# A change to a kernel

A Trainium2 kernel in raw Bass. Each change is traced through the code before it is run; then its result is given, and at the end why.

## The inputs

The reference program's inputs, by name, type and shape:

~~~text
x: float32 [32, 128, 128]
cond_1024: float32 [32, 128]
ctx_1024: float32 [32, 77, 128]
mask_BxS_bf0: bool [32, 128]
mask_BxS2_bf0: bool [32, 77]
L0_xcond_q_mu: float32 [1, 1, 128]
L0_xcond_q_logsig: float32 [1, 1, 128]
L0_xcond_lnkv_g: float32 [128]
L0_xcond_lnkv_b: float32 [128]
L0_xcond_lnq_g: float32 [128]
L0_xcond_lnq_b: float32 [128]
L0_xcond_lnm_g: float32 [128]
L0_xcond_lnm_b: float32 [128]
L0_xcond_lnp_g: float32 [128]
L0_xcond_lnp_b: float32 [128]
L0_xcond_wk: float32 [128, 128]
L0_xcond_bk: float32 [128]
L0_xcond_wv: float32 [128, 128]
L0_xcond_bv: float32 [128]
L0_xcond_wq: float32 [128, 128]
L0_xcond_bq: float32 [128]
L0_xcond_wu: float32 [128, 128]
L0_xcond_bu: float32 [128]
L0_xcond_w1: float32 [128, 128]
L0_xcond_b1: float32 [128]
L0_xcond_w2: float32 [128, 128]
L0_xcond_b2: float32 [128]
L0_ffn_Wq: float32 [128, 256]
L0_ffn_bq: float32 [256]
L0_ffn_bn_gamma: float32 [32]
L0_ffn_bn_beta: float32 [32]
L0_ffn_sub_key0: float32 [32, 16]
L0_ffn_sub_key1: float32 [32, 16]
L0_ffn_expert_down: float32 [128, 128]
L0_ffn_expert_up: float32 [128, 128]
L1_xcond_attn1_wq: float32 [128, 1024]
L1_xcond_attn1_wk: float32 [128, 1024]
L1_xcond_attn1_wv: float32 [128, 1024]
L1_xcond_attn1_wo: float32 [1024, 128]
L1_xcond_attn1_bo: float32 [128]
L1_xcond_attn2_wq: float32 [128, 1024]
L1_xcond_attn2_wk: float32 [128, 1024]
L1_xcond_attn2_wv: float32 [128, 1024]
L1_xcond_attn2_wo: float32 [1024, 128]
L1_xcond_attn2_bo: float32 [128]
L1_xcond_ff_w1: float32 [128, 1024]
L1_xcond_ff_b1: float32 [1024]
L1_xcond_ff_w2: float32 [512, 128]
L1_xcond_ff_b2: float32 [128]
L1_xcond_norm1_w: float32 [128, 256]
L1_xcond_norm1_b: float32 [256]
L1_xcond_norm2_w: float32 [128, 256]
L1_xcond_norm2_b: float32 [256]
L1_xcond_norm3_w: float32 [128, 256]
L1_xcond_norm3_b: float32 [256]
L1_ffn_W_qkv: float32 [128, 384]
L1_ffn_b_qkv: float32 [384]
L1_ffn_W_gate: float32 [128, 8]
L1_ffn_b_gate: float32 [8]
L1_ffn_W_experts: float32 [8, 128, 128]
L1_ffn_b_experts: float32 [8, 128]
L2_xcond_W: float32 [128, 128]
L2_xcond_kernel: float32 [256, 384]
L2_xcond_recurrent_kernel: float32 [128, 384]
L2_xcond_bias: float32 [384]
L2_ffn_gate_w: float32 [128, 8]
L2_ffn_gate_b: float32 [8]
L2_ffn_w1: float32 [8, 128, 512]
L2_ffn_b1: float32 [8, 512]
L2_ffn_w2: float32 [8, 512, 128]
L2_ffn_b2: float32 [8, 128]
L3_xcond_n1_w: float32 [6, 256, 128]
L3_xcond_n1_b: float32 [6, 256]
L3_xcond_n2_w: float32 [6, 256, 128]
L3_xcond_n2_b: float32 [6, 256]
L3_xcond_n3_w: float32 [6, 256, 128]
L3_xcond_n3_b: float32 [6, 256]
L3_xcond_qkv_w: float32 [6, 384, 128]
L3_xcond_so_w: float32 [6, 128, 128]
L3_xcond_cq_w: float32 [6, 128, 128]
L3_xcond_ck_w: float32 [6, 128, 128]
L3_xcond_cv_w: float32 [6, 128, 128]
L3_xcond_co_w: float32 [6, 128, 128]
L3_xcond_f1_w: float32 [6, 512, 128]
L3_xcond_f1_b: float32 [6, 512]
L3_xcond_f2_w: float32 [6, 128, 512]
L3_xcond_f2_b: float32 [6, 128]
L3_ffn_W_fc: float32 [512, 128]
L3_ffn_ln_w: float32 [512]
L3_ffn_ln_b: float32 [512]
L3_ffn_W_proj: float32 [128, 512]
~~~

## The kernel

This version passes the check below. Parts that the changes do not touch are left out, as marked.

~~~python
from contextlib import ExitStack
import numpy as np
import concourse.bass as bass
from concourse import mybir
SECTIONS = "ACDEFGHI"
F32 = mybir.dt.float32
U8 = mybir.dt.uint8
BF16 = mybir.dt.bfloat16
F16 = mybir.dt.float16
ALU = mybir.AluOpType
ACT = mybir.ActivationFunctionType
AX = mybir.AxisListType
B = 32
S = 128
D = 128
CL = 77
U = 4
NG = B // U
UC = U * CL
NH = 16
HD = D // NH
HL = 8
QUAD = 4
ROWS = QUAD * HD
NU = U * NH // HL
# ... lines 26 to 31 left out
SIGNALS = [
    "loaded", "loaded_q", "stored", "vector_step", "scalar_step", "pool_step",
    "var_ready", "rstd_ready", "z_ready", "zT_done", "xnT_ready",
    "scores_done", "shifted", "exp_done", "turned", "pT_ready", "pv_done", "o_normed",
# ... lines 36 to 39 left out
    "peaks_turned", "half_peaked", "shift_ready", "again_done", "o_read", "o_flipped",
    "peaks_ready", "low_ready", "masked_a", "masked_v", "saved", "table_ready", "outer_ready", "cand_ready",
# ... lines 42 to 44 left out
        self.eng, self.sem, self.n = eng, sem, 0
# ... lines 46 to 49 left out
def build(nc, dram, out):
    with ExitStack() as ctx:
        def sb(name, shape, dt=F32, scope=ctx):
            return scope.enter_context(nc.sbuf_tensor(name, shape, dt))
        sem = {name: ctx.enter_context(nc.semaphore(name)) for name in SIGNALS}
        numbers = sorted(s.num for s in sem.values())
# ... lines 56 to 81 left out
        ones_b = sb("ones_b", [128, 128], BF16)
        ident_b = sb("ident_b", [128, 128], BF16)
        own_row = sb("own_row", [128, QUAD])
        peak = sb("peak", [128, NH])
        peak_parts = sb("peak_parts", [128, 128], BF16)
        shift = sb("shift", [128, QUAD, S], BF16)
        den = sb("den", [128, NH])
        oT = sb("oT", [128, QUAD * S])
        bias_raw = sb("bias_raw", [3, EXPERTS * D])
        bias_part = sb("bias_part", [3, 2, EXPERTS * D], BF16)
        ps = ctx.enter_context(nc.psum_tensor("ps", [128, 8, 512], F32))
        def per(bank, n=D):
            return ps[:, bank, 0:U * n].rearrange("p (u d) -> p u d", u=U)
        def ln_vector(dve, step, r, src, dst=None, rows=128, n=U):
            dst = dst or (lambda u: zn[0:rows, u, 0:D])
            for u in range(n):
                last = nc.vector.bn_stats(stats[0:rows, u, :], src(u))
            step(last)
            for u in range(n):
                last = nc.vector.bn_aggr(mv[0:rows, u, :], stats[0:rows, u, :])
            step(last)
            nc.vector.tensor_scalar(veps[0:rows, 0:n], mv[0:rows, 0:n, 1], LN_EPS, None, ALU.add).then_inc(sem["var_ready"], 1)
            dve.wait_ge(sem["rstd_ready"], r + 1)
            for u in range(n):
                last = nc.vector.tensor_scalar(dst(u), src(u), mv[0:rows, u, 0:1], rstd[0:rows, u:u + 1],
                                               ALU.subtract, ALU.mult)
            return last
        def ln_pool(pool, r, rows=128, n=U):
            pool.wait_ge(sem["var_ready"], r + 1)
            nc.gpsimd.tensor_tensor(rstd[0:rows, 0:n], veps[0:rows, 0:n], neghalf[0:rows, 0:n],
                                    ALU.pow).then_inc(sem["rstd_ready"], 1)
        def turn_rows(pe, r, bank=0, rows=128):
            pe.wait_ge(sem["z_ready"], r + 1)
            for u in range(U):
                last = nc.tensor.transpose(ps[:, bank, u * rows:(u + 1) * rows], zn[0:rows, u, 0:D],
                                           ident[0:rows, 0:rows])
# ... lines 118 to 121 left out
        def attn_tensor(pe, a, keys, q_of, k_of, v_of):
            def scores(n):
                u, half = n // 2, n % 2
                if n >= 2:
                    pe.wait_ge(sem["shifted"], NU * a + n - 1)
                for i in range(HL):
                    last = nc.tensor.matmul(ps[:, SCORE + 2 * half + i % 2, (i // 2) * S:(i // 2) * S + keys],
                                            q_of(HL * half + i, u), k_of(HL * half + i, u), start=True, stop=True)
                last.then_inc(sem["scores_done"], 1)
            def turn(n):
                N = NU * a + n
                pe.wait_ge(sem["exp_done"], N + 1)
                if N >= 1:
                    pe.wait_ge(sem["pT_ready"], 2 * N)
# ... lines 136 to 140 left out
            def values(n):
                N, u, half = NU * a + n, n // 2, n % 2
                pe.wait_ge(sem["pT_ready"], 2 * N + 2)
                if N >= 1:
                    pe.wait_ge(sem["o_normed"], N)
                for i in range(HL):
                    last = nc.tensor.matmul(ps[:, OUT + i // 4, (i % 4) * S:(i % 4 + 1) * S], pT[0:keys, n % 2, i, :],
                                            v_of(HL * half + head_at(i), u), start=True, stop=True)
                last.then_inc(sem["pv_done"], 1)
            scores(0)
            scores(1)
            for n in range(NU):
# ... lines 153 to 155 left out
                values(n)
        def attn_vector(dve, step, a, keys, o_of):
            def shift(n):
                N, half = NU * a + n, n % 2
                view = ps[:, SCORE + 2 * half:SCORE + 2 * half + 2, :].rearrange(
                    "p b (s k) -> p (b s) k", s=4)[:, :, 0:keys]
                dve.wait_ge(sem["scores_done"], N + 1)
                m = mx[:, n % 2, :]
                step(nc.vector.tensor_reduce(m, view, AX.X, ALU.max))
                if N >= 2:
                    dve.wait_ge(sem["turned"], 2 * N - 2)
# ... lines 167 to 169 left out
            def norm(n):
                N, u, half = NU * a + n, n // 2, n % 2
                dve.wait_ge(sem["pv_done"], N + 1)
                p = ps[:, OUT:OUT + 2, :].rearrange("p b (h d) -> p b h d", d=S)
                r = rec[:, n % 2, :].rearrange("p (b h) -> p b h", b=2)
                step(nc.vector.reciprocal(r, p[:, :, :, WIDE]))
                nc.vector.tensor_tensor(
                    o_of(u)[:, HL * half * WIDE:HL * (half + 1) * WIDE].rearrange("p (h b d) -> p b h d", b=2, d=WIDE),
                    p[:, :, :, 0:WIDE], r.unsqueeze(3).broadcast_to([128, 2, HL // 2, WIDE]),
                    ALU.mult).then_inc(sem["o_normed"], 1)
            shift(0)
            for n in range(NU):
                if n + 1 < NU:
                    shift(n + 1)
                norm(n)
        def attn_scalar(act, a, keys, scale):
            def exponential(n):
                act.wait_ge(sem["shifted"], NU * a + n + 1)
                nc.scalar.activation(e[:, n % 2, 0:HL * keys], e[:, n % 2, 0:HL * keys], ACT.Exp,
                                     scale=scale).then_inc(sem["exp_done"], 1)
            for n in range(NU):
                N = NU * a + n
                exponential(n)
                if N >= 2:
                    act.wait_ge(sem["pv_done"], N - 1)
                for b in range(2):
                    act.wait_ge(sem["turned"], 2 * N + b + 1)
                    nc.scalar.activation(pT[0:keys, n % 2, 4 * b:4 * b + 4, :],
                                         ps[0:keys, TURN + b, :].rearrange("p (h s) -> p h s", h=4),
                                         ACT.Copy).then_inc(sem["pT_ready"], 1)
        HP = HD + 1
        def mask_keys(eng, src, km, blocks, at):
            for m in range(QUAD):
                if eng == "vector" and m < 2:
                    nc.vector.tensor_scalar(km[:, m, at], src[:, at], blocks[:, m:m + 1], None, ALU.mult).then_inc(sem["masked_v"], 1)
                if eng == "scalar" and m >= 2:
                    nc.scalar.activation(km[:, m, at], src[:, at], ACT.Copy, scale=blocks[:, m:m + 1]).then_inc(sem["masked_a"], 1)
# ... lines 207 to 213 stand in the diff
                nc.tensor.matmul(ps[:, bank, 0:2 * S].rearrange("p (s k) -> p s k", s=2), ones_b[:],
                                 ones_b[:].unsqueeze(1).broadcast_to([128, 2, S]), start=True, stop=True, skip_group_check=True)
        def small_tensor(pe, first, units, keys, q_of, km_of, vt_of, low_of, ready, ready_values, meanwhile=None, area_free=None):
            rows = lambda r: slice(ROWS * r, ROWS * (r + 1))
            def scores(u):
                N = first + u
                ready(u)
# ... lines 221 to 227 stand in the diff
                        nc.tensor.matmul(view(r), ones_b[ROWS * r:ROWS * r + 1, :],
                                         low_of(u)[ROWS * r:ROWS * r + 1, :].unsqueeze(1).broadcast_to([1, QUAD, keys]),
                                         start=True, stop=False, skip_group_check=True)
                for r in range(QUAD):
                    last = nc.tensor.matmul(view(r), q_of(u)[rows(r), :], km_of(u)[rows(r), :, :],
                                            start=(low_of is None), stop=True, skip_group_check=True)
                last.then_inc(sem["scores_done"], 1)
            def turn_peaks(u):
                pe.wait_ge(sem["peaks_ready"], first + u + 1)
# ... lines 237 to 259 stand in the diff
                N = first + u
                if half == 0:
                    ready_values(u)
                pe.wait_ge(sem["exp_done"], 2 * N + half + 1)
                if half == 0 and N >= 1:
                    pe.wait_ge(sem["o_normed"], N)
                for c in range(2):
                    r = 2 * half + c
                    for s in range(QUAD):
                        last = nc.tensor.matmul(ps[PAD_COLS * s:PAD_COLS * (s + 1), FLAT, r * S:(r + 1) * S], vt_of(u)[0:keys, QUAD * r + s, :],
                                                e[0:keys, half, (QUAD * c + s) * S:(QUAD * c + s + 1) * S], start=True, stop=True,
                                                skip_group_check=True)
                last.then_inc(sem["pv_done"], 1)
            def flip(u):
                pe.wait_ge(sem["o_read"], first + u + 1)
                for r in range(QUAD):
                    last = nc.tensor.transpose(ps[:, FLAT, r * S:(r + 1) * S], oT[:, r * S:(r + 1) * S], ident[:, :])
                last.then_inc(sem["o_flipped"], 1)
            scores(0)
            keep_clock(12, FLAT)
            for u in range(units):
                turn_peaks(u)
# ... lines 282 to 295 stand in the diff
            flip(units - 1)
        def small_vector(dve, step, first, units, keys, o_of, meanwhile=None):
            by_group = lambda t: t.rearrange("p (r s) -> p r s", s=QUAD)
            parts = peak_parts[:].rearrange("p (r k) -> p r k", k=ROWS)
            def peaks(u):
                dve.wait_ge(sem["scores_done"], first + u + 1)
                for half in range(2):
                    view = ps[:, 2 * half:2 * half + 2, :].rearrange("p b (s k) -> p (b s) k", s=QUAD)[:, :, 0:keys]
                    last = nc.vector.tensor_reduce(peak[:, HL * half:HL * (half + 1)], view, AX.X, ALU.max, negate=True)
                    if half == 0:
                        last.then_inc(sem["half_peaked"], 1)
                step(last)
            def split_peaks(u):
                step(nc.vector.tensor_copy(parts[:, :, 0:QUAD], by_group(peak[:])))
                nc.vector.tensor_tensor(parts[:, :, QUAD:2 * QUAD], by_group(peak[:]), parts[:, :, 0:QUAD],
                                        ALU.subtract).then_inc(sem["peaks_ready"], 1)
            def spread_peaks(u):
                dve.wait_ge(sem["peaks_turned"], first + u + 1)
                nc.vector.tensor_tensor(shift[:], ps[:, PEAKS, 0:S].unsqueeze(1).broadcast_to([128, QUAD, S]),
                                        own_row[:].unsqueeze(2).broadcast_to([128, QUAD, S]), ALU.mult).then_inc(sem["shift_ready"], 1)
            def norm(u):
                dve.wait_ge(sem["o_flipped"], first + u + 1)
                p = ps[:, FLAT, :].rearrange("p (h d) -> p h d", d=PAD_COLS)
                step(nc.vector.reciprocal(den[:], p[:, :, HD]))
                nc.vector.tensor_tensor(o_of(u).rearrange("p (h d) -> p h d", d=HD), p[:, :, 0:HD],
# ... lines 321 to 331 stand in the diff
                meanwhile(units)
            norm(units - 1)
# ... lines 334 to 340 stand in the diff
                                     bias=low(u) if low else 0.0).then_inc(sem["exp_done"], 1)
            def flatten(u):
                N = first + u
                act.wait_ge(sem["pv_done"], 2 * N + 2)
                if N >= 1:
                    act.wait_ge(sem["o_flipped"], N)
                nc.scalar.activation(oT[:], ps[:, FLAT, :], ACT.Copy).then_inc(sem["o_read"], 1)
# ... lines 348 to 360 stand in the diff
            n = wide.shape[1]
            raw, hi, mid, at = bias_raw[:, 0:n], bias_part[:, 0, 0:n], bias_part[:, 1, 0:n], wide[0:3, :]
            step(nc.vector.memset(wide, 0.0))
            if src is not None:
                step(nc.vector.tensor_copy(raw, src))
            step(nc.vector.tensor_copy(hi, raw))
            step(nc.vector.tensor_tensor(raw, raw, hi, ALU.subtract))
            step(nc.vector.tensor_copy(mid, raw))
            step(nc.vector.tensor_tensor(raw, raw, mid, ALU.subtract))
# ... lines 370 to 372 left out
        def lay_bias(out, wide):
            nc.tensor.matmul(out, ones_b[:], wide, start=True, stop=False, skip_group_check=True)
        def for_each(wide, n=D):
            return wide.unsqueeze(1).broadcast_to([128, U, n])
        def split(step, src, part, rest_):
            step(nc.vector.tensor_copy(part(0), src))
            nc.vector.tensor_tensor(rest_, src, part(0), ALU.subtract)
            step(nc.vector.tensor_tensor(part(1), src, part(0), ALU.subtract))
            return nc.vector.tensor_tensor(part(2), rest_, part(1), ALU.subtract)
        with nc.Block() as block:
# ... lines 383 to 391 left out
            def _(dve):
                nc.vector.memset(ones[:], 1.0)
                nc.vector.memset(neghalf[:], -0.5)
                nc.vector.memset(ones_b[:], 1.0)
# ... lines 396 to 417 left out
        def stage_slots():
            with ExitStack() as st:
# ... lines 420 to 430 left out
                def each(name, shape, first=None):
                    return [first or sb(f"A_{name}0", shape, scope=st), sb(f"A_{name}1", shape, scope=st)]
# ... lines 433 to 481 left out
                def bank(j, k):
                    return 4 * j + k
                with nc.Fori(0, NG // 2) as g2:
                    with nc.Block() as block:
                        @block.vector
                        def _(dve):
# ... lines 488 to 492 left out
                            def ln(r, src, rows=128, signal=None):
                                for j in range(2):
                                    for u in range(U):
                                        last = nc.vector.bn_stats(statss[j][0:rows, u, :], src(j, u))
                                step(last)
                                for j in range(2):
                                    for u in range(U):
                                        last = nc.vector.bn_aggr(mvs[j][0:rows, u, :], statss[j][0:rows, u, :])
                                step(last)
                                for j in range(2):
                                    nc.vector.tensor_scalar(vepss[j][0:rows], mvs[j][0:rows, :, 1], LN_EPS, None, ALU.add).then_inc(sem["var_ready"], 1)
                                for j in range(2):
                                    dve.wait_ge(sem["rstd_ready"], at(r, j))
                                    for u in range(U):
                                        last = nc.vector.tensor_scalar(zns[j][0:rows, u, 0:D], src(j, u), mvs[j][0:rows, u, 0:1],
                                                                       rstds[j][0:rows, u:u + 1], ALU.subtract, ALU.mult)
# ... lines 509 to 515 left out
                            ln(0, lambda j, u: ctx_tm[:, g2 * (2 * U) + j * U + u, :], rows=CL, signal="z_ready")
# ... lines 517 to 523 left out
                            for it in range(3):
# ... lines 525 to 531 left out
                                for j in range(2):
                                    ar, attn = ars[j], attns[j]
                                    dve.wait_ge(sem["exp_done"], at(it, j))
# ... lines 535 to 565 left out
                        def _(pool):
                            for r in range(12):
                                rows = CL if r == 0 else 128
                                for j in range(2):
                                    pool.wait_ge(sem["var_ready"], at(r, j))
                                    nc.gpsimd.tensor_tensor(rstds[j][0:rows], vepss[j][0:rows], neghalf[0:rows, 0:U],
                                                            ALU.pow).then_inc(sem["rstd_ready"], 1)
                        @block.scalar
                        def _(act):
# ... lines 575 to 584 left out
                            for it in range(3):
# ... lines 586 to 591 left out
                                for j in range(2):
                                    act.wait_ge(sem["shifted"], at(it, j))
                                    nc.scalar.activation(attns[j][:], attns[j][:], ACT.Exp, scale=float(D) ** 0.5).then_inc(sem["exp_done"], 1)
                                for j in range(2):
                                    act.wait_ge(sem["o_turned"], at(it, j))
# ... lines 597 to 604 left out
                        def _(pe):
                            def turn(k, rows=128):
                                for j in range(2):
                                    pe.wait_ge(sem["z_ready"], at(k, j))
                                    for u in range(U):
                                        last = nc.tensor.transpose(ps[:, bank(j, 0), u * rows:(u + 1) * rows], zns[j][0:rows, u, 0:D],
                                                                   ident[0:rows, 0:rows])
                                    last.then_inc(sem["zT_done"], 1)
                            def through(j, src, m, bias):
                                lay_bias(per(bank(j, 1)), for_each(bias[:]))
                                for u in range(U):
                                    last = nc.tensor.matmul(per(bank(j, 1))[:, u, :], src[:, u * S:(u + 1) * S], w[m][:], start=False,
                                                            stop=(u == U - 1), skip_group_check=True)
                                return last
                            turn(0, rows=CL)
# ... lines 620 to 649 left out
                                    last.then_inc(sem["o_turned"], 1)
                                for j in range(2):
                                    pe.wait_ge(sem["oT_ready"], at(it, j))
# ... lines 653 to 669 left out
        def stage_product_keys():
            QH, KEYS, HALF, TOP, E = 8, 32, 16, 4, D
# ... lines 672 to 675 left out
            with ExitStack() as st:
# ... lines 677 to 794 left out
                with nc.Fori(0, NG) as g:
                    with nc.Block() as block:
                        @block.vector
                        def _(dve):
                            step = Steps(dve, sem["vector_step"])
                            ln_vector(dve, step, 0, lambda u: x_all[:, g * U + u, :]).then_inc(sem["z_ready"], 1)
                            def select(u):
# ... lines 802 to 816 left out
                                dve.wait_ge(sem["exp_done"], u + 1)
# ... lines 818 to 824 left out
                                first = ex[:, b].rearrange("p (h a) k -> p h a k", a=2)[:, :, 0, 4:KEYS]
                                nc.vector.tensor_reduce(tail[:, b:b + 1], first, AX.XY, ALU.add)
# ... lines 827 to 861 left out
                        def _(act):
# ... lines 863 to 866 left out
                            for u in range(U):
# ... lines 868 to 873 left out
                                nc.scalar.activation(ex[:, b], cand[:, b, :, 0:KEYS], ACT.Exp).then_inc(sem["exp_done"], 1)
                            act.wait_ge(sem["o_turned"], 1)
                            nc.scalar.activation(yT[:], ps[:, 5, :], ACT.Copy).then_inc(sem["oT_ready"], 1)
                        @block.tensor
                        def _(pe):
# ... lines 879 to 883 left out
                            for u in range(U):
# ... lines 885 to 889 left out
                                nc.tensor.matmul(ps[:, b, :], z_u, wkey[:], start=False, stop=True, skip_group_check=True)
                                lay_bias(ps[:, 2 + b, 0:NQ], bqw[:])
                                nc.tensor.matmul(ps[:, 2 + b, 0:NQ], z_u, wq[:], start=False, stop=True,
                                                 skip_group_check=True).then_inc(sem["scores_done"], 1)
# ... lines 894 to 896 left out
                            last.then_inc(sem["o_turned"], 1)
                            pe.wait_ge(sem["oT_ready"], 1)
# ... lines 899 to 920 left out
        def stage_block():
            W, INNER, NB = D // 2, NH * D // 2, NH // 2
            with ExitStack() as st:
# ... lines 924 to 984 left out
                with nc.Fori(0, NG) as g:
                    with nc.Block() as block:
# ... lines 987 to 1049 left out
                        def empty_turned(eng, k0, odd):
                            for c in range(odd, 2 * U, 2):
                                u, half = c // 2, c % 2
# ... lines 1053 to 1135 left out
        def stage_attn_experts():
            with ExitStack() as st:
# ... lines 1138 to 1177 left out
                with nc.Fori(0, NG) as g:
                    with nc.Block() as block:
                        @block.tensor
                        def _(pe):
# ... lines 1182 to 1187 left out
                            for u in range(U):
                                last = nc.tensor.matmul(per(7)[:, u, :], xnT[:, u * S:(u + 1) * S], wqkv[:, 2 * D:3 * D], start=False,
                                                        stop=(u == U - 1), skip_group_check=True)
                            last.then_inc(sem["v_done"], 1)
                            lay_bias(per(TURN, EXPERTS), for_each(bg[:], EXPERTS))
                            for u in range(U):
                                last = nc.tensor.matmul(per(TURN, EXPERTS)[:, u, :], xnT[:, u * S:(u + 1) * S], wg[:], start=False,
                                                        stop=(u == U - 1), skip_group_check=True)
                            last.then_inc(sem["gate_done"], 1)
                            for u in range(U):
                                if u >= 2:
                                    pe.wait_ge(sem["expert_ready"], u - 1)
                                for c in range(2):
                                    bank = 2 * (u % 2) + c
                                    lay_bias(ps[:, bank, :], be[:, c * 512:(c + 1) * 512])
                                    last = nc.tensor.matmul(ps[:, bank, :], xnT[:, u * S:(u + 1) * S], we[:, c * 512:(c + 1) * 512], start=False,
                                                            stop=True, skip_group_check=True)
# ... lines 1205 to 1207 left out
                            def ready(u):
                                if u % 2 == 0:
                                    pe.wait_ge(sem["masked_v"], u + 2)
                                    pe.wait_ge(sem["masked_a"], u + 2)
# ... lines 1212 to 1257 left out
        def stage_gru():
            CH, CB = 2, B // 2
            RUN = 16
            with ExitStack() as st:
# ... lines 1262 to 1292 left out
                def parts(step, made, src, part, rest_):
                    step(nc.vector.tensor_tensor(part(0), made[0], made[1], made[2]))
                    nc.vector.tensor_tensor(rest_, src, part(0), ALU.subtract)
                    step(nc.vector.tensor_tensor(part(1), src, part(0), ALU.subtract))
                    return nc.vector.tensor_tensor(part(2), rest_, part(1), ALU.subtract)
# ... lines 1298 to 1343 left out
                with nc.Fori(0, S // RUN) as n:
                    with nc.Block() as block:
# ... lines 1346 to 1351 left out
                        def _(pe):
                            def score(t, c):
# ... lines 1354 to 1356 left out
                                for j in range(CB):
                                    b = CB * c + j
                                    for i in range(3):
                                        last = nc.tensor.matmul(ps[:, 4 * c, 3 * j:3 * j + 3 - i], encW[:, i, b, :], hp[:, b, 0:3 - i],
                                                                start=(i == 0), stop=(i == 2), skip_group_check=True)
                                last.then_inc(sem["scores_done"], 1)
                            def of_token(t, c):
# ... lines 1364 to 1366 left out
                                for i in range(3):
                                    for a, b in PRODUCTS:
                                        nc.tensor.matmul(gate(i), gate_p["x"][:, a, i * D:(i + 1) * D], xloc[:, b, t, mine(c)],
                                                         start=(i == 0 and a + b == 0), stop=False, skip_group_check=True)
                            def of_state(t, c):
                                gate = lambda i: ps[:, gate_bank(t, c), i * CB:(i + 1) * CB]
                                for i in range(3):
                                    for a, b in PRODUCTS:
                                        nc.tensor.matmul(gate(i if i < 2 else 3), gate_p["h"][:, a, i * D:(i + 1) * D], hp[:, mine(c), b],
                                                         start=False, stop=(i == 2 and a == 2), skip_group_check=True)
# ... lines 1377 to 1379 left out
                            def turn_weights(t, c):
                                pe.wait_ge(sem["exp_done"], CH * t + c + 1)
                                nc.tensor.transpose(ps[0:CL, 4 * c + 1, 128:128 + CB], ex[:, c, :], ident[0:CB, 0:CB]).then_inc(sem["o_turned"], 1)
                            def attend(t, c):
                                pe.wait_ge(sem["pT_ready"], CH * t + c + 1)
                                nc.tensor.matmul(ps[:, attended_bank(t, c), 128:128 + 2 * CB], ones16[0:CL, :], eT[:, c].rearrange("p j i -> p (j i)"),
                                                 start=True, stop=True, skip_group_check=True)
                                for j in range(CB):
                                    for i in range(3):
                                        m = 2 if i < 2 else 1
                                        last = nc.tensor.matmul(ps[:, attended_bank(t, c), 2 * j:2 * j + m], ctxp[:, i, CB * c + j, :], eT[:, c, j, 0:m],
                                                                start=(i == 0), stop=(i == 2), skip_group_check=True)
                                last.then_inc(sem["pv_done"], 1)
                            def late(t, c):
                                pe.wait_ge(sem["o_normed"], CH * t + c + 1)
                                for i in range(3):
                                    for a, b in PRODUCTS:
                                        last = nc.tensor.matmul(ps[:, gate_bank(t, c), i * CB:(i + 1) * CB], gate_p["c"][:, a, i * D:(i + 1) * D], cvp[:, c, :, b],
                                                                start=False, stop=(a == 2), skip_group_check=True)
# ... lines 1399 to 1402 left out
                            for t in range(RUN):
                                for part in (score, turn_scores):
                                    for c in range(CH):
                                        part(t, c)
# ... lines 1407 to 1409 left out
                                for part in (attend, late):
                                    for c in range(CH):
                                        part(t, c)
# ... lines 1413 to 1416 left out
                        def _(dve):
# ... lines 1418 to 1428 left out
                                dve.wait_ge(sem["o_turned"], CH * t + c + 1)
# ... lines 1430 to 1458 left out
                            for t in range(RUN):
                                for part in (scores, maximum, turned, attended):
                                    for c in range(CH):
                                        part(t, c)
# ... lines 1463 to 1469 left out
                        def _(act):
                            def exponentials(t, c):
                                act.wait_ge(sem["cand_ready"], CH * t + c + 1)
                                nc.scalar.activation(ex[:, c, :], ps[0:CB, 4 * c + 1, 0:CL], ACT.Exp, bias=nm[:, c:c + 1]).then_inc(sem["exp_done"], 1)
# ... lines 1474 to 1503 left out
        def stage_moe():
            with ExitStack() as st:
# ... lines 1506 to 1534 left out
                with nc.Fori(0, NG) as g:
                    with nc.Block() as block:
                        @block.tensor
                        def _(pe):
# ... lines 1539 to 1541 left out
                            for u in range(U):
                                last = nc.tensor.matmul(per(TURN, EXPERTS)[:, u, :], xnT[:, u * S:(u + 1) * S], wg[:], start=False,
                                                        stop=(u == U - 1), skip_group_check=True)
# ... lines 1545 to 1550 left out
                            for x in range(EXPERTS):
# ... lines 1552 to 1557 left out
                                for u in range(U):
                                    for c in range(4):
                                        last = nc.tensor.matmul(per(OUT + x % 2)[:, u, :], hid[:, x % 2, c, u * S:(u + 1) * S], w2[:, x, c, :],
                                                                start=False, stop=(c == 3), skip_group_check=True)
# ... lines 1562 to 1604 left out
        def stage_layers():
            with ExitStack() as st:
# ... lines 1607 to 1621 left out
                heads = sb("H_heads", [D, QUAD], scope=st)
# ... lines 1623 to 1625 left out
                km = sb("H_km", [D, 2, QUAD, U * S], scope=st)
# ... lines 1627 to 1720 left out
                with nc.Fori(0, LAYERS) as l:
                    with nc.Block() as block:
                        PAIRS = B // 2
# ... lines 1724 to 1745 left out
                        def _(pe):
# ... lines 1747 to 1760 left out
                            def outputs(a, p, part, m):
                                if part == 0:
                                    pe.wait_ge(sem["o_normed"], B * a + 2 * p + 2)
                                    if PAIRS * a + p:
                                        pe.wait_ge(sem["mix_added"], PAIRS * a + p)
                                    for k in range(2):
                                        last = nc.tensor.transpose(ps[:, PEAKS, AREA.start + k * S:AREA.start + (k + 1) * S],
                                                                   o8[:, (2 * p + k) % U, :], ident[:])
                                    last.then_inc(sem["o_turned"], 1)
                                else:
                                    pe.wait_ge(sem["oT_ready"], PAIRS * a + p + 1)
                                    for k in range(2):
                                        last = nc.tensor.matmul(ps[:, PEAKS, AREA.start + k * D:AREA.start + (k + 1) * D],
                                                                o8T[:, p % 2, k * S:(k + 1) * S], w[m][:], start=True, stop=True)
                                    last.then_inc(sem["mix_done"], 1)
                            def during(a, m):
                                def pieces(u):
                                    if u == B:
                                        outputs(a, PAIRS - 2, 0, m)
                                    elif u % 2 == 0 and u >= 4:
                                        outputs(a, (u - 4) // 2, 0, m)
                                    elif u >= 5:
                                        outputs(a, (u - 5) // 2, 1, m)
                                return pieces
                            def area_free(a):
                                def waits(u):
                                    if u % 2 == 0 and u >= 6:
                                        pe.wait_ge(sem["mix_added"], PAIRS * a + (u - 6) // 2 + 1)
                                    elif u % 2 and u >= 5:
                                        pe.wait_ge(sem["oT_ready"], PAIRS * a + (u - 5) // 2 + 1)
                                return waits
                            def attend(a, keys, low, m):
# ... lines 1793 to 1800 stand in the diff
                                        pe.wait_ge(sem["xnT_ready"], NG * (a + 1))
                                        pe.wait_ge(sem["v_read"], NG * (a + 1))
                                def ready_values(u):
                                    if u % U == 0:
                                        pe.wait_ge(sem["spread"], NG * a + u // U + 1)
                                small_tensor(pe, B * a, B, keys, lambda u: qr[:, u * S:(u + 1) * S],
                                             lambda u: km[:, (u // U) % 2, :, (u % U) * keys:(u % U + 1) * keys],
                                             lambda u: vt[:, (u // U) % 2, u % U], lambda u: low[:, u * keys:(u + 1) * keys],
                                             ready, ready_values, during(a, m), area_free(a))
# ... lines 1810 to 1830 left out
                            outputs(SELF, PAIRS - 2, 1, "so_w")
                            turn(CROSS, 0)
                            outputs(SELF, PAIRS - 1, 0, "so_w")
                            for g in range(NG):
                                mine = ctxT[:, g * UC:(g + 1) * UC]
                                project(CROSS, g, 1, "ck_w", "cks_w", mine)
                                if g == 0:
                                    outputs(SELF, PAIRS - 1, 1, "so_w")
# ... lines 1839 to 1844 left out
                                for u in range(U):
                                    last = nc.tensor.matmul(per(FLAT)[0:CL, u, :], mine[:, u * CL:(u + 1) * CL], w["cv_w"][:], start=True, stop=True)
                                last.then_inc(sem["v_done"], 1)
                            pe.wait_ge(sem["mix_added"], PAIRS)
                            attend(CROSS, CL, low_c, "co_w")
                            outputs(CROSS, PAIRS - 2, 1, "co_w")
                            turn(FEED, 0)
                            outputs(CROSS, PAIRS - 1, 0, "co_w")
                            turn(FEED, 1)
                            outputs(CROSS, PAIRS - 1, 1, "co_w")
# ... lines 1855 to 1861 left out
                            for g in range(NG):
# ... lines 1863 to 1869 left out
                                if g == 1:
                                    pe.wait_ge(sem["mix_added"], 2 * PAIRS)
                                lay_bias(per(6 + g % 2), for_each(f2b[:]))
                                for c in range(4):
                                    for u in range(U):
                                        last = nc.tensor.matmul(per(6 + g % 2)[:, u, :], hid[:, g % 2, c, u * S:(u + 1) * S], f2[:, c, :], start=False,
                                                                stop=(c == 3), skip_group_check=True)
                                last.then_inc(sem["ffn_done"], 1)
                        @block.scalar
                        def _(act):
# ... lines 1880 to 1883 left out
                                    last = nc.scalar.activation(xnT2[g % 2][:, u * S:(u + 1) * S], ps[:, 4 + g % 2, u * S:(u + 1) * S], ACT.Identity,
                                                                bias=gb[:, r, 1, b:b + 1], scale=gb[:, r, 0, b:b + 1])
                                last.then_inc(sem["xnT_ready"], 1)
                            def take_out(a, p):
                                act.wait_ge(sem["o_turned"], PAIRS * a + p + 1)
                                nc.scalar.activation(o8T[:, p % 2, :], ps[:, PEAKS, AREA], ACT.Copy).then_inc(sem["oT_ready"], 1)
                            def take_rows(r, g):
                                act.wait_ge(sem["v_done"], NG * r + g + 1)
                                n, bank = (S, 6 + g % 2) if r == SELF else (CL, FLAT)
# ... lines 1893 to 1909 stand in the diff
                            for g in range(NG):
                                if g + 1 < NG:
                                    affine(SELF, g + 1)
                                take_rows(SELF, g)
                                if g == 2:
                                    mask(SELF, 0, 2)
                                    mask(SELF, 0, 3)
                            small_scalar(act, 0, B, S, lambda u: lowT_s[:, u:u + 1], during(SELF))
                            affine(CROSS, 0)
                            take_out(SELF, PAIRS - 1)
                            for g in range(NG):
# ... lines 1921 to 1923 left out
                                if g == 2:
                                    mask(CROSS, 0, 2)
                                    mask(CROSS, 0, 3)
                            small_scalar(act, B, B, CL, lambda u: lowT_c[:, u:u + 1], during(CROSS))
                            affine(FEED, 0)
                            take_out(CROSS, PAIRS - 1)
# ... lines 1930 to 1939 left out
                        def _(dve):
# ... lines 1941 to 1951 left out
                            def mask(a, g):
                                n = tokens(a, 1)[1]
                                dve.wait_ge(sem["table_ready"], job(a, g, 1) + 1)
                                for m in range(2):
                                    nc.vector.tensor_scalar(km[:, g % 2, m, 0:n], rotated(a, 1, g), heads[:, m:m + 1], None,
                                                            ALU.mult).then_inc(sem["masked_v"], 1)
# ... lines 1958 to 1965 left out
                            def add_outputs(a, p):
                                dve.wait_ge(sem["mix_done"], PAIRS * a + p + 1)
                                at = slice(2 * p, 2 * p + 2)
                                nc.vector.tensor_tensor(y_all[:, at], y_all[:, at], ps[:, PEAKS, AREA].rearrange("p (u d) -> p u d", u=2),
                                                        ALU.add).then_inc(sem["mix_added"], 1)
                                dve.wait_ge(sem["mix_added"], PAIRS * a + p + 1)
                                step(row_statistics(lambda u: y_all[:, u, :], range(at.start, at.stop)))
                            def during(a):
                                def pieces(u):
                                    if u == B:
                                        add_outputs(a, PAIRS - 3)
# ... lines 1977 to 1984 stand in the diff
                            normalise(SELF, 0)
                            step(nc.vector.tensor_scalar(nb[:, :, 0], nb[:, :, 0], 1.0, None, ALU.add))
                            dve.wait_ge(sem["proj_done"], 1)
                            nc.vector.tensor_tensor(gb[:].rearrange("p n c b -> p (n c) b"),
                                                    ps[:, gb_bank, 0:6 * B].rearrange("p (n b) -> p n b", b=B),
                                                    nb[:].rearrange("p n c -> p (n c)").unsqueeze(2).broadcast_to([D, 6, B]), ALU.add).then_inc(sem["gate_ready"], 1)
                            normalise(SELF, 1)
                            for g in range(NG):
                                rotate(SELF, g, 0)
# ... lines 1994 to 1996 left out
                                if g == 2:
                                    mask(SELF, 0)
                            small_vector(dve, step, 0, B, S, lambda u: o8[:, u % U, :], during(SELF))
                            add_outputs(SELF, PAIRS - 2)
                            normalise(CROSS, 0)
                            normalise(CROSS, 1)
                            for g in range(NG):
                                rotate(CROSS, g, 1)
                                if g == 0:
                                    add_outputs(SELF, PAIRS - 1)
# ... lines 2007 to 2010 left out
                                if g == 2:
                                    mask(CROSS, 0)
                            bias_rows(step, f2b[:], f2b_raw[:])
                            small_vector(dve, step, B, B, CL, lambda u: o8[:, u % U, :], during(CROSS))
                            add_outputs(CROSS, PAIRS - 2)
                            normalise(FEED, 0)
                            normalise(FEED, 1)
                            add_outputs(CROSS, PAIRS - 1)
# ... lines 2019 to 2156 left out
def kernel(**inputs):
# ... lines 2158 to 2185 left out
    half = HD // 2
    inv = (1.0 / 10000.0 ** (np.arange(half, dtype=f32) / f32(half))).astype(f32)
# ... lines 2188 to 2192 left out
    rows = np.arange(D) // 16
    arrays["head_mask"] = np.tile(np.repeat(np.eye(4, dtype=f32), HD, axis=0), (4, 1)) * f32(HD ** -0.5)
    arrays["own_row"] = np.tile(np.eye(4, dtype=f32), (32, 1)) * (np.arange(D) % 32 < 8)[:, None].astype(f32)
    arrays["block_mask"] = (rows[:, None] == np.arange(8)[None, :]).astype(f32)
# ... lines 2197 to 2206 left out
~~~

## The check

Each version is built for the chip and then run in the instruction-level simulator with its race detector on. The run must end, and the outputs must be finite and agree with the reference within bounds. A version can fail by a data race, a semaphore race, a deadlock, NaN or inf, wrong values, a read of memory that it has not written, or a refusal by the build. The simulator fills memory that was never written with NaN and refuses most reads of bytes that still belong to an earlier tile.

## Change 1, to the kernel above

~~~diff
--- before.py
+++ after.py
@@ -207,7 +207,7 @@
         def pair_of(pair, n=S):
             return slice(pair * 2 * n, (pair + 1) * 2 * n)
         PAD_COLS = 32
-        AGAIN, FLAT, PEAKS = (4, 0), 6, 7
+        AGAIN, FLAT, PEAKS = (0, 4), 6, 7
         AREA = slice(256, 512)
         def keep_clock(n, bank):
             for _ in range(n):
@@ -221,7 +221,7 @@
                 if N >= 1:
                     pe.wait_ge(sem["peaks_ready"], N)
                 if N >= 2:
-                    pe.wait_ge(sem["exp_done"], 2 * N - 2)
+                    pe.wait_ge(sem["exp_done"], 2 * N - 3)
                 view = lambda r: ps[:, r, :].rearrange("p (s k) -> p s k", s=QUAD)[:, :, 0:keys]
                 if low_of:
                     for r in range(QUAD):
@@ -237,23 +237,20 @@
                 if area_free:
                     area_free(u)
                 nc.tensor.matmul(ps[:, PEAKS, 0:S], peak_parts[:], ident_b[:], start=True, stop=True).then_inc(sem["peaks_turned"], 1)
-            def again(u, half):
+            def again(u):
                 N = first + u
-                bank = AGAIN[half]
-                if half == 0:
-                    pe.wait_ge(sem["shift_ready"], N + 1)
-                    if N >= 1:
-                        pe.wait_ge(sem["exp_done"], 2 * N - 1)
-                elif u + 1 < units:
+                pe.wait_ge(sem["shift_ready"], N + 1)
+                if u + 1 < units:
                     pe.wait_ge(sem["half_peaked"], N + 2)
-                for c in range(2):
-                    at = ROWS * (2 * half + c)
-                    nc.tensor.matmul(ps[0:keys, bank + c, :].rearrange("p (s t) -> p s t", s=QUAD), ones_b[at:at + 2 * QUAD, 0:keys],
-                                     shift[at:at + 2 * QUAD, :, :], start=True, stop=False, skip_group_check=True)
+                if N >= 1:
+                    pe.wait_ge(sem["exp_done"], 2 * N)
+                bank = lambda r: AGAIN[r // 2] + r % 2
+                for r in range(QUAD):
+                    nc.tensor.matmul(ps[0:keys, bank(r), :].rearrange("p (s t) -> p s t", s=QUAD), ones_b[ROWS * r:ROWS * r + 2 * QUAD, 0:keys],
+                                     shift[ROWS * r:ROWS * r + 2 * QUAD, :, :], start=True, stop=False, skip_group_check=True)
                 for s in range(QUAD):
-                    for c in range(2):
-                        r = 2 * half + c
-                        last = nc.tensor.matmul(ps[0:keys, bank + c, s * S:(s + 1) * S], km_of(u)[rows(r), s, :],
+                    for r in range(QUAD):
+                        last = nc.tensor.matmul(ps[0:keys, bank(r), s * S:(s + 1) * S], km_of(u)[rows(r), s, :],
                                                 q_of(u)[rows(r), :], start=False, stop=True, skip_group_check=True)
                 last.then_inc(sem["again_done"], 1)
             def values(u, half):
@@ -282,14 +279,16 @@
                 if u + 1 < units:
                     scores(u + 1)
                 if u:
+                    values(u - 1, 0)
                     values(u - 1, 1)
-                again(u, 0)
+                if meanwhile:
+                    pe.wait_ge(sem["shift_ready"], first + u + 1)
+                    meanwhile(u)
+                again(u)
                 if u:
                     flip(u - 1)
-                if meanwhile:
-                    meanwhile(u)
-                again(u, 1)
-                values(u, 0)
+                keep_clock(3, PEAKS)
+            values(units - 1, 0)
             values(units - 1, 1)
             if meanwhile:
                 meanwhile(units)
@@ -321,11 +320,11 @@
                                         den[:].unsqueeze(2).broadcast_to([128, NH, HD]), ALU.mult).then_inc(sem["o_normed"], 1)
             for u in range(units):
                 peaks(u)
-                if u >= 2:
-                    norm(u - 2)
                 split_peaks(u)
                 if meanwhile:
                     meanwhile(u)
+                if u >= 2:
+                    norm(u - 2)
                 spread_peaks(u)
             norm(units - 2)
             if meanwhile:
@@ -334,7 +333,7 @@
         def small_scalar(act, first, units, keys, low=None, meanwhile=None):
             def exponential(u, half):
                 N = first + u
-                act.wait_ge(sem["again_done"], 2 * N + half + 1)
+                act.wait_ge(sem["again_done"], N + 1)
                 if N >= 1:
                     act.wait_ge(sem["pv_done"], 2 * N + half - 1)
                 nc.scalar.activation(e[0:keys, half, :], ps[0:keys, AGAIN[half]:AGAIN[half] + 2, :].rearrange("p b t -> p (b t)"), ACT.Exp,
@@ -348,13 +347,15 @@
             for u in range(units):
                 if u:
                     flatten(u - 1)
+                if meanwhile:
+                    meanwhile(u, 0)
                 exponential(u, 0)
+                exponential(u, 1)
                 if meanwhile:
-                    meanwhile(u)
-                exponential(u, 1)
+                    meanwhile(u, 1)
             flatten(units - 1)
             if meanwhile:
-                meanwhile(units)
+                meanwhile(units, 0)
         def take_values(step, bank, vt, rows):
             return nc.vector.tensor_copy(vt[0:rows, :, :, 0:HD], per(bank)[0:rows].rearrange("p u (h d) -> p u h d", d=HD))
         def bias_rows(step, wide, src=None):
@@ -1793,8 +1794,8 @@
                                 def ready(u):
                                     g = u // U
                                     if u % U == 0:
-                                        pe.wait_ge(sem["masked_v"], 2 * (NG * a + g + 1))
-                                        pe.wait_ge(sem["masked_a"], 2 * (NG * a + g + 1))
+                                        pe.wait_ge(sem["masked_v"], 2 * (a + 1))
+                                        pe.wait_ge(sem["masked_a"], (QUAD * NG - 2) * a + QUAD * g + 2)
                                         pe.wait_ge(sem["table_ready"], job(a, g, 0) + 1)
                                     if u == 0:
                                         pe.wait_ge(sem["rope_done"], 2 * NG * (a + 1))
@@ -1893,17 +1894,19 @@
                                 nc.scalar.activation(values_all[0:n, group(g), :], per(bank)[0:n], ACT.Copy).then_inc(sem["v_read"], 1)
                             def mask(a, g, m):
                                 n = tokens(a, 1)[1]
-                                if m == 2:
+                                if m == (2 if g == 0 else 0):
                                     act.wait_ge(sem["table_ready"], job(a, g, 1) + 1)
                                 nc.scalar.activation(km[:, g % 2, m, 0:n], rotated(a, 1, g), ACT.Copy, scale=heads[:, m:m + 1]).then_inc(sem["masked_a"], 1)
                             def during(a):
-                                def pieces(u):
-                                    if u == B:
-                                        take_out(a, PAIRS - 2)
-                                    elif u % 2 == 0 and u >= 4:
-                                        take_out(a, (u - 4) // 2)
-                                    if u % U in (1, 2) and u + U < B:
-                                        mask(a, u // U + 1, u % U + 1)
+                                def pieces(u, part):
+                                    if part == 0:
+                                        if u == B:
+                                            take_out(a, PAIRS - 2)
+                                        elif u % 2 == 0 and u >= 4:
+                                            take_out(a, (u - 4) // 2)
+                                    elif u % U < 2 and u + U < B:
+                                        mask(a, u // U + 1, 2 * (u % U))
+                                        mask(a, u // U + 1, 2 * (u % U) + 1)
                                 return pieces
                             act.wait_ge(sem["gate_ready"], 1)
                             affine(SELF, 0)
@@ -1977,8 +1980,6 @@
                                         row_moments(step, group(NG - 2))
                                     elif u % 2 == 0 and u >= 6:
                                         add_outputs(a, (u - 6) // 2)
-                                    elif u % U == 1 and u + U < B:
-                                        mask(a, u // U + 1)
                                     elif u % U == 3 and u >= 11:
                                         row_moments(step, group((u - 11) // U))
                                 return pieces
~~~

### Trace

1. The diff, in order.
 - `AGAIN` moves from banks (4, 0) to (0, 4).
 - The `exp_done` wait of `scores` drops from 2N-2 to 2N-3.
 - `again` covers both halves in one go: one `again_done` per unit, with waits on `shift_ready`, `half_peaked` and `exp_done`.
 - The tensor loop moves both `values(u - 1, ...)` calls ahead, adds a `shift_ready` wait before `meanwhile(u)`, and adds `keep_clock(3, PEAKS)` on bank 7.
 - Vector `norm(u - 2)` moves after `meanwhile(u)`.
 - Scalar waits on `again_done` N+1 and calls `meanwhile(u, part)`.
 - The masks of groups 1 and up all move to the scalar engine, and the counts in `ready` change.
 - The vector `mask` call leaves `during`.

2. Do banks 0 and 1 survive being shared by `scores` and `again`? At u=0, PE writes `scores(1)` into banks 0..3, then `again(0)` into 0, 1, 4, 5. `pe.wait_ge(sem["half_peaked"], N + 2)` needs 2, meaning that `peaks(1)` has read banks 0 and 1. At u=1, `scores(2)` has N=2 and waits for `exp_done` 1, which is `exponential(0, 0)`, the reader of banks 0 and 1. In general 2(N+2)-3 = 2N+1 is exactly the first exponential of the unit whose `again` lies there. Banks 2 and 3 are covered by `peaks_ready` >= N.

3. At the turn to CROSS, N=32 and `scores` waits only for 61, while banks 0 and 1 were last read at count 63. PE has by then passed `values(31, 1)`, which waits for `exp_done` 64, so its own order closes the gap.

4. Banks 4 and 5 and the `e` buffer. `again(u)` waits for `exp_done` 2N, both exponentials of u-1. `exponential(u, half)` waits for `pv_done` 2N+half-1, which is `values(u-1, half)`: 2N-1 for half 0 and 2N for half 1. The single `again_done` per unit gives 1..32 and then 33..64 against the new N+1. The counts agree.

5. Does the new order deadlock? A middle trip, u=6:
 - PE `turn_peaks(6)` needs `mix_added` 1 through `area_free`. DVE gives it in `meanwhile(6)`, from `mix_done` 1 of PE trip 5.
 - `values(5, 0)` needs `o_normed` 5, `norm(4)`, which DVE runs in trip 6 after `flip(4)` of PE trip 5.
 - DVE then runs `spread_peaks(6)`, which releases `shift_ready` 7. PE runs `outputs(0, 1, 0)`, and its `o_normed` 4 has already been met.
 - ACT runs `flatten(5)`, `take_out(1)` and the exponentials after `again(6)`.

 On the last trip, `meanwhile(32)` needs `o_normed` 30, and `norm(29)` is in DVE trip 31. No cycle appears.

6. Mask counts. SELF group 0 gives two on each engine. Groups 1..7 give four each on ACT: 2+28 = 30 = `(QUAD * NG - 2)`. `ready` for g asks 4g+2, and CROSS starts at 30. `masked_v` is 2 per layer half, as `2 * (a + 1)` says. `table_ready` is waited for at m=0 for g>0 and at m=2 for g=0, the first mask on that engine each time.

7. `km` reuse: masks for g+1 run after `exponential(4g, 1)`, hence after `again(4g)`. The last reader of that half is `again(4g-1)`, earlier in PE's order and in completion, since the Trainium skill's TensorE page has matmuls complete in program order. `heads[:, m:m + 1]` with m=0, 1 is a legal per-partition scale. The km half is safe.

8. Now `keep_clock(3, PEAKS)`. It issues `ps[:, bank, 0:2 * S]` with bank 7, columns 0..255, on all partitions. Are columns 0..127, read by `spread_peaks(u)`, finished with? `again(u)` waits for `shift_ready` N+1, so yes. `AREA = slice(256, 512)` is disjoint in bytes, and its writers use whole `start=True` groups or transposes, so the cleared bits harm no sum.

9. Who else accesses bank 7 then? `take_out` reads `ps[:, PEAKS, AREA]` on ACT, and `add_outputs` reads the same on DVE. The Trainium skill's PSUM page says that two engines on one bank and quadrant collide even at disjoint columns, so an order is needed.

10. SELF, trip u=4, by hand.
 - PE: wait `shift_ready` 5, `outputs(0, 0, 0)` transposes into AREA and raises `o_turned` to 1; then `again(4)` waits for `half_peaked` 6 and `exp_done` 8; `flip(3)` waits for `o_read` 4; then `keep_clock(3, PEAKS)`.
 - ACT: `flatten(3)` raises `o_read` to 4, then `take_out(0, 0)` waits for `o_turned` 1 and reads bank 7, raising `oT_ready` to 1, then the exponentials of unit 4.

 Does any PE wait imply `oT_ready` 1? `exp_done` 8 belongs to unit 3, and `o_read` 4 comes just before `take_out` on ACT. `half_peaked` 6 and `shift_ready` 5 come from DVE, which does not depend on this `take_out`. None does. The wait for `oT_ready` 1 stands only in `area_free(5)` and `outputs(..., 1, ...)` of the next trip, after the keep-clock matmuls.

11. Trip u=5 does the same with DVE. `outputs(0, 0, 1)` raises `mix_done` to 1, and `add_outputs(0, 0)` in DVE trip 6 reads bank 7. PE's trip 5 waits reach DVE only as far as `half_peaked` 7, from `peaks(6)`, earlier than `add_outputs`. `mix_added` 1 is waited for only by `area_free(6)`. So this pair is unordered too.

12. Could the check ignore disjoint columns? `area_free` already stands before the `turn_peaks` matmul, which writes only columns 0..127 of bank 7. It waits for precisely the two AREA readers. The new `shift_ready` wait before `meanwhile(u)` likewise separates accesses to disjoint columns of that bank. The kernel keeps order by bank everywhere except at the added line.

13. `stage_attn_experts` also uses these helpers; its call lines are left out, so nothing is concluded there.

14. The bank sharing, counts and buffers close, and no deadlock or stale value was found. The fault is that `keep_clock(3, PEAKS)` writes bank 7 with no wait for `take_out` on even trips or `add_outputs` on odd ones, first at u=4 of the first layer. The missing order is the same on every schedule, though actual overlap depends on timing. The expected failure is a PSUM bank conflict, reported as a data race.

Verdict before the run: it fails with a data race (chance of passing: 14 in 100).

### Result

The version failed with a data race.

~~~text
PsumBankConflict: PSUM bank conflict (core 0): PE WRITE(ps) and the earlier Activation READ(ps) both use PSUM bank 7, partitions 0-31, and nothing orders them: the earlier instruction is Activation instruction #2404 and engine PE is only synchronized with Activation instructions through #2403.
Prior Instruction I-17186 : ACT Activation wait:S[o_turned]>=1 out=[dt.float32@H_o8T_set:[[512, 128], [1, 256]]] in=[dt.float32@ps_set+3840:[[4096, 128], [1, 256]], 0, 1, 0] func=ActivationFunctionType.Copy  update:S[oT_ready]++1
Current Instruction I-12602 :  PE Matmult out=[dt.float32@ps_set+3584:[[4096, 128], [1, 256]]] in=[dt.bfloat16@ones_b_set:[[128, 128], [0, 2], [1, 128]], dt.bfloat16@ones_b_set:[[128, 128], [1, 128]]] start_tensor_calc=True stop_tensor_calc=True tile_size=(128, 128) tile_position=(0, 0) 
~~~

## Trying a fix

Step 10 found it: Activation #2404, the `take_out` read at ps+3840 that raises `oT_ready`, is unordered before PE's `keep_clock` write at ps+3584. Step 11 gives the `add_outputs` twin. Calling `area_free(u + 1)` first supplies both waits while keeping the added matmuls.

~~~diff
--- before.py
+++ after.py
@@ -288,4 +288,6 @@
                 if u:
                     flip(u - 1)
+                if area_free:
+                    area_free(u + 1)
                 keep_clock(3, PEAKS)
             values(units - 1, 0)
~~~

Trip 4 now waits for `oT_ready` 1 and trip 5 for `mix_added` 1 before bank 7 is written. The next `turn_peaks` makes the same waits with no PE work between, so no cycle is added. The last trip asks for 14 of `mix_added`, which `add_outputs(a, 13)` gives after `norm(30)`, released by `flip(30)` just before. The remaining risk is a second fault hidden by the first, likely in left-out lines. Chance of passing: 88 in 100.

The patched version passed the check.

The patched version passed, but was not run on a chip. This confirms a cure: both `AREA` readers of bank 7 now precede the filler. From trip 5 on, odd trips' filler waits for `add_outputs`, which in trips 5 to 29 follows `split_peaks(u + 1)`. In the last trip it follows `norm(30)`, and `values(31, 0)` waits behind it too. One detail before the run was inexact: the filler matmuls and a `peaks_ready` wait do stand between the new waits and those of `turn_peaks`. The filler raises no semaphore, so still no cycle is added. By the printed waits, placing the filler in `turn_peaks`, after `area_free(u)`, would also order the pairs; that was not run.

## Why change 1 failed

The deciding rule is in the Trainium skill's PSUM page: two engines in one bank and quadrant at once collide even at disjoint columns, raising `PSUM_COLLISION`, and colliding reads mostly return wrong data. On a chip the fault would show only when the two accesses overlap in time. Before the change the loop had no filler in this bank, and `area_free` stood ahead of the `turn_peaks` write.

The trace in hindsight. The forecast was right, and step 10 decided it. One detail of step 11 is false: `mix_added` 1 is not waited for only by `area_free(6)`, because `outputs(0, 1, 0)` of PE trip 6 also waits for it through `pe.wait_ge(sem["mix_added"], PAIRS * a + p)`. Both waits come after the filler of trip 5, so the step's conclusion stands. Step 1 is also wrong that both `values(u - 1, ...)` calls move ahead: `values(u - 1, 1)` keeps its place, and `values(u - 1, 0)` moves later, from the end of trip u-1 to after `turn_peaks(u)` and `scores(u + 1)` in trip u. The verdict does not rest on it. The result settles the doubt of step 12, whether disjoint columns excuse the pair: the checker goes by bank and partitions. The second pair, in step 11, follows from the code but was not reported in a run of its own; the patched version orders both. Step 13 left the other stage open and drew nothing from it.

To carry over. When matmuls are added, filler included, list every read or write by the scalar or vector engine in the PSUM bank and quadrants they write, other columns included, and find the wait that orders each one before or after the added matmuls.
